# A change to a kernel

A Trainium2 kernel in raw Bass. Each change is traced through the code before it is run; then its result is given, and at the end why.

## The inputs

The reference program's inputs, by name, type and shape:

~~~text
L0_attn_h: float32 [8, 512, 256]
L0_attn_W0: float32 [256, 768]
L0_attn_W1: float32 [256, 768]
L0_ffn_centroids: float32 [8, 256]
L0_ffn_gamma: float32 [8, 256]
L0_ffn_beta: float32 [8, 256]
L0_ffn_W1: float32 [8, 1024, 256]
L0_ffn_b1: float32 [8, 1024]
L0_ffn_W2: float32 [8, 256, 1024]
L0_ffn_b2: float32 [8, 256]
L1_attn_xw: float32 [256]
L1_attn_rW: float32 [256, 256]
L1_attn_kW: float32 [256, 256]
L1_attn_vW: float32 [256, 256]
L1_attn_gW: float32 [256, 256]
L1_attn_r_la: float32 [64, 256]
L1_attn_r_lb: float32 [256, 64]
L1_attn_r_ll: float32 [256]
L1_attn_k_la: float32 [64, 256]
L1_attn_k_lb: float32 [256, 64]
L1_attn_k_ll: float32 [256]
L1_attn_v_la: float32 [64, 256]
L1_attn_v_lb: float32 [256, 64]
L1_attn_v_ll: float32 [256]
L1_attn_g_la: float32 [64, 256]
L1_attn_g_lb: float32 [256, 64]
L1_attn_g_ll: float32 [256]
L1_attn_d_la: float32 [64, 256]
L1_attn_d_lb: float32 [256, 64]
L1_attn_d_ll: float32 [256]
L1_attn_ln_w: float32 [16]
L1_attn_ln_b: float32 [16]
L1_attn_oW: float32 [256, 256]
L1_attn_init_state: float32 [16, 16, 16]
L1_attn_u: float32 [256]
L1_ffn_w_ln1: float32 [256]
L1_ffn_Wq: float32 [256, 1024]
L1_ffn_Wkva: float32 [256, 64]
L1_ffn_Wkvb: float32 [32, 512]
L1_ffn_Wo: float32 [1024, 256]
L1_ffn_w_ln2: float32 [256]
L1_ffn_Wgate: float32 [256, 8]
L1_ffn_expert_bias: float32 [8]
L1_ffn_Wg: float32 [8, 256, 128]
L1_ffn_Wu: float32 [8, 256, 128]
L1_ffn_Wd: float32 [8, 128, 256]
L1_ffn_sWg: float32 [1, 256, 128]
L1_ffn_sWu: float32 [1, 256, 128]
L1_ffn_sWd: float32 [1, 128, 256]
~~~

## The kernel

This version passes the check below. Parts that the changes do not touch are left out, as marked.

~~~python
from contextlib import ExitStack
import concourse.bass as bass
import numpy as np
from concourse import mybir
F32 = mybir.dt.float32
BF16 = mybir.dt.bfloat16
I32 = mybir.dt.int32
U32 = mybir.dt.uint32
ALU = mybir.AluOpType
ACT = mybir.ActivationFunctionType
X = mybir.AxisListType.X
P = 128
B, T, D = 8, 512, 256
NT = T // P
KD = D // P
# ... lines 16 to 25 left out
NH, ND, RD = 16, 32, 32
LORA = 64
# ... lines 28 to 45 left out
        at, n = CONST[name]
# ... lines 47 to 79 left out
    def __init__(self, tensor, at=0):
        self.tensor, self.at = tensor, at
# ... lines 82 to 108 left out
def phase_a(nc, io, dram, mem, spare, const, bank, w1s, w2s, pos_all, tile_expert, ffn_loaded):
    with ExitStack() as ctx:
        def sem(name):
            return ctx.enter_context(nc.semaphore("a_" + name))
# ... lines 113 to 202 left out
        def _(pe):
# ... lines 204 to 217 left out
            def unit(b, u):
                n, layer, m = UNIT_AT[b, u], u // 2, u % 2
                if n >= 2:
                    pe.wait_ge(gru_sig, 5 * (n - 2) + 5)
                    pe.wait_ge(gru_read, n - 1)
                if layer == 0:
                    pe.wait_ge(h0_done, KD * b + KD)
                else:
                    pe.wait_ge(h_ready, UNIT_AT[b, 1] + 1)
                if (b, u) == (0, 2):
                    pe.wait_ge(weights1_in, 16)
                for k in range(KD):
                    for q in range(3):
                        last = nc.tensor.matmul(bank[3 * (n % 2) + q][:, :], gru_w[layer][:, k, q * D + m * P:q * D + (m + 1) * P],
                                                source(b, u)[:, k, :], start=(k == 0), stop=(k == KD - 1))
                last.then_inc(gru_mm, 1)
# ... lines 234 to 281 left out
        def _(act):
# ... lines 283 to 288 left out
            def unit(b, u):
                n = UNIT_AT[b, u]
                act.wait_ge(gru_mm, n + 1)
                if n >= 2:
                    act.wait_ge(h_ready, n - 1)
                for x, (q, scale) in enumerate(((0, 1.0), (1, 1.0), (1, -1.0), (2, 1.0), (2, -1.0))):
                    nc.scalar.activation(sig[n % 2][x], bank[3 * (n % 2) + q][:, :], ACT.Sigmoid, scale=scale).then_inc(gru_sig, 1)
# ... lines 296 to 328 left out
        def _(v):
# ... lines 330 to 355 left out
            def unit(b, u):
                n = UNIT_AT[b, u]
                hidden = bank[3 * (n % 2)]
                s_hid, s_gate, s_rest, s_proj, kept = sig[n % 2]
                v.wait_ge(gru_sig, 5 * n + 1)
                nc.vector.scalar_tensor_tensor(s_hid, hidden[:, :], 0.5, s_hid, ALU.add, ALU.max).then_inc(gru_read, 1)
                v.wait_ge(gru_read, n + 1)
                v.wait_ge(gru_sig, 5 * n + 2)
                nc.vector.tensor_tensor(s_gate, s_hid, s_gate, ALU.mult).then_inc(gru_step, 1)
                v.wait_ge(gru_step, 2 * n + 1)
                v.wait_ge(gru_sig, 5 * n + 3)
                nc.vector.tensor_tensor_scan(s_hid, s_rest, s_gate, 0.0, ALU.mult, ALU.add).then_inc(gru_scan, 1)
                v.wait_ge(gru_scan, n + 1)
                v.wait_ge(gru_sig, 5 * n + 4)
                nc.vector.tensor_tensor(s_hid, s_hid, s_proj, ALU.mult).then_inc(gru_step, 1)
                v.wait_ge(gru_step, 2 * n + 2)
                if n > UNIT_AT[ROUTED, 0]:
                    v.wait_ge(gru_sig, 5 * n + 5)
                    nc.vector.tensor_tensor(kept, kept, source(b, u)[:, u % 2, :], ALU.mult).then_inc(kept_h, 1)
                v.wait_ge(kept_h, n + 1)
                if u < 2:
                    dst = h1[b % 2]
                else:
                    dst = h2
                    if b:
                        v.wait_ge(s_turned, 2 * b)
                nc.vector.tensor_tensor(dst[:, u % 2, :], s_hid, kept, ALU.add).then_inc(h_ready, 1)
# ... lines 383 to 462 left out
        def _(g):
# ... lines 464 to 468 left out
            def unit(b, u):
                n = UNIT_AT[b, u]
                if u < 2:
                    g.wait_ge(h0_done, KD * b + u + 1)
                else:
                    g.wait_ge(h_ready, UNIT_AT[b, u - 2] + 1)
                g.wait_ge(gru_sig, 5 * n + 5)
                nc.gpsimd.tensor_tensor(sig[n % 2][4], sig[n % 2][4], source(b, u)[:, u % 2, :], ALU.mult).then_inc(kept_h, 1)
# ... lines 477 to 494 left out
def phase_b(nc, io, dram, mem, const, bank, w1s, w2s, tile_expert, ffn_loaded, loads, weights_in):
    with ExitStack() as ctx:
        def sem(name):
            return ctx.enter_context(nc.semaphore("b_" + name))
# ... lines 499 to 646 left out
        def _(v):
# ... lines 648 to 684 left out
            def base(k, u):
                u = u % RING
                v.wait_ge(b2_in[u], 4 * k - (4 * u - 16))
                nc.vector.scalar_tensor_tensor(xs[u][:, 0:D], b2[u], xs[u][:, D:D + 1], xs[u][:, 0:D],
                                               ALU.mult, ALU.add).then_inc(base_done, 1)
# ... lines 690 to 723 left out
PAIRS = NH // 2
HGROUP = 4
GROUPS = NH // HGROUP
PSTEPS = PAIRS * NT
STEPS = NH * NT
GSTEPS = 2 * NT
CHUNKS = GROUPS * NT
INV_BANK = 3
UNITS = KD * HD
LAG = 2
PROBS = 2 * LAG
PRODS = 6
# ... lines 736 to 743 stand in the diff
    for n in range(AHEAD, STEPPED):
        parts += [("scan", n), ("outer", n + 1)]
    steps, at = [[] for _ in range(LAG)], 0
    for i in range(LAG, PSTEPS):
        n = 2 if i % NT == 0 and i > NT else 1
# ... lines 749 to 752 left out
PARTS = parts_by_step()
UNIT_STEP = [LAG] * AHEAD + [i for i in range(PSTEPS) for name, n in PARTS[i] if name == "scan"]
class Outputs:
    def __init__(self, table, banks, credit=1):
        self.at = {name: n for n, (name, _) in enumerate(table)}
# ... lines 758 to 762 left out
    def bank(self, name):
        return self.banks[self.at[name] % self.nbank]
# ... lines 765 to 767 left out
    def made(self, b, name):
        return self.n * b + (self.at[name] + 1)
    def read(self, b, name):
        mine = self.order[self.reader[name]]
        return len(mine) * b + (mine.index(name) + 1 + self.credit)
SECOND = 10320 + KD - HD * P // 2 + KD * 64 - NH * ND
QKV = "sp0 sp1 lat q2 q3 q4 q5 q6 q7".split()
# ... lines 775 to 777 left out
        ("xb0", "a"), ("xb1", "a"), ("pr_r0", "a"), ("pr_r1", "a"), ("ckv", "v"), ("q0", "v"), ("q1", "v"),
        ("pr_g0", "a"), ("pr_g1", "a")] + [(x, "v" if x[0] in "qs" else "a") for x in QKV])
def _experts():
    for e in range(ME + 2):
        if e <= ME:
# ... lines 783 to 792 stand in the diff
         "lb_w": top.take(3, D), "rkvg_w": {x: top.take(KD, D) for x in "rkvg"}, "kva_w": top.take(KD, 2 * (ND + RD)),
         "q_w": top.take(KD, NH * 64), "o_w": top.take(KD, D),
         "wo_w": top.take(NH // HGROUP, D), "gate_w": top.take(KD, ME), "gate_b": top.take(ME)}
    loads = [(w["tail"], io["const"][:, NCONST_A:NCONST]), (w["vecs"], io["vecs"][:, :]),
             (w["lb_w"], io["lbT"].rearrange("(g p) n -> p g n", p=P)),
             (w["wo_w"], io["Wo"].rearrange("(g p) n -> p g n", p=P)), (w["gate_b"], io["gate_b"][:, :].broadcast_to([P, ME]))]
    for dst, name in ([(w["la_w"], "laT"), (w["kva_w"], "kva2"), (w["q_w"], "L1_ffn_Wq"), (w["o_w"], "oWT"),
                       (w["gate_w"], "L1_ffn_Wgate")] + [(w["rkvg_w"][x], x + "WT") for x in "rkvg"]):
        loads.append((dst, io[name].rearrange("(k p) n -> p k n", p=P)))
    return w, loads
def phase_c(nc, io, dram, mem, const, psum, bank, pos_all, second, second_loads, weights_in, out):
    with ExitStack() as ctx:
        def sem(name):
            return ctx.enter_context(nc.semaphore("c_" + name))
        pre = Outputs(PRE, PRE_BANKS)
        post = Outputs(POST, POST_BANKS, credit=1)
        last_g, last_u = f"g{ME}", f"u{ME}"
        tail, vecs, la_w, lb_w, rkvg_w, q_w, kva_w, o_w, wo_w, gate_w, gate_b = (
            second[x] for x in "tail vecs la_w lb_w rkvg_w q_w kva_w o_w wo_w gate_w gate_b".split())
        def table(name):
            at = CONST[name][0] - NCONST_A
            return tail[:, at:at + CONST[name][1]]
        red = table("red").rearrange("p (g c) -> p g c", c=32)
        spread, mean_m, mask, cos, sin = (table(x) for x in ("spread", "mean", "mask", "cos", "sin"))
        VEC = {}
        at = 0
# ... lines 819 to 843 left out
        neg_max, row_sum, row_inv = mem.take(STEPS), mem.take(STEPS), mem.take(STEPS)
        row_inv_wide = mem.take(NT, P)
# ... lines 846 to 858 left out
        early = Arena(mem.tensor, turned_at)
# ... lines 860 to 865 left out
        early = Arena(mem.tensor, probs_at)
# ... lines 867 to 869 left out
        early = Arena(mem.tensor, prods_at)
        shuf = [early.take(T) for _ in range(2)]
        early = Arena(mem.tensor, qT_at)
        qn_w, kvb_w = early.take(GROUPS, D), early.take(GROUPS, ND)
        yT = [qT[:, 2 * i, :] for i in range(NH // HGROUP)]
        sq, inv = [proj["v"][:, 0, :], kv[0]], [proj["k"][:, 0, :], kv[1]]
        ready_b = sem("ready_b")
        vo_mm, q_mm, q_folded, vo_folded = sem("vo_mm"), sem("q_mm"), sem("q_folded"), sem("vo_folded")
# ... lines 878 to 884 left out
        made = sem("made")
        made2 = sem("made2")
        a_read, v_read = sem("a_read"), sem("v_read")
        a_read2, v_read2 = sem("a_read2"), sem("v_read2")
# ... lines 889 to 904 left out
        sq_done, inv_done, ln_step, o_done = (sem(x) for x in ("sq", "inv", "ln_step", "o_done"))
# ... lines 906 to 970 left out
        def _(pe):
            ident = const[:, 0:P]
            def begin(b, name, table, sems):
                old = table.before(name)
                if old is not None:
                    pe.wait_ge(sems[table.reader[old]], table.read(b, old))
            pre_read, post_read = {"a": a_read, "v": v_read}, {"a": a_read2, "v": v_read2, "h": hid_done}
            whole = bank[LAST_BANK]
            def product(b, name, pairs, rows=slice(0, P)):
                begin(b, name, pre, pre_read)
                dst = bank[pre.bank(name)]
                for n, (w, x) in enumerate(pairs):
                    last = nc.tensor.matmul(dst[rows, :], w, x, start=(n == 0), stop=(n == len(pairs) - 1))
                last.then_inc(made, 1)
            def turn(dst, src, name, b, table, sems, signal):
                begin(b, name, table, sems)
# ... lines 987 to 993 left out
            def lora_pair(b, x, z, th_tile):
                for m in range(KD):
# ... lines 996 to 1001 left out
                    last.then_inc(made, 2)
            def project(b, x):
                src = mix[x]
                pe.wait_ge(mixed, 10 * b + 2 * MIX_ORDER.index(x) + 2)
                for m in range(KD):
                    product(b, f"pr_{x}{m}", [(rkvg_w[x][:, k, m * P:(m + 1) * P], src[:, k, :]) for k in range(KD)])
            def query(b, i):
                product(b, f"q{i}", [(q_w[:, k, i * P:(i + 1) * P], xbT[:, k, :]) for k in range(KD)])
            def fold_values():
                for half in range(2):
                    for i in range(HGROUP):
                        rows = slice(ND * i, ND * i + ND)
                        for g in (2 * half, 2 * half + 1):
                            last = nc.tensor.matmul(bank[2 * half][rows, (g % 2) * D:(g % 2 + 1) * D], kvb_w[rows, g, :], wo_w[rows, g, :],
                                                    start=True, stop=True)
                    last.then_inc(vo_mm, 1)
            def fold_queries(pair):
                for i in (2 * pair, 2 * pair + 1):
                    rows = slice(ND * i, ND * i + ND)
                    for g in range(GROUPS):
                        for k in range(KD):
                            at = (g * KD + k) * ND
                            last = nc.tensor.matmul(bank[4 + i][:, at:at + ND], qn_w[rows, g, k * P:(k + 1) * P], kvb_w[rows, g, :],
                                                    start=True, stop=True)
                last.then_inc(q_mm, 1)
            def scores(b, i):
                p, qt = i // NT, i % NT
                n = (qt + 1) * P
                if i < LAG:
                    pe.wait_ge(v_read, pre.read(b, ("q3", "q5")[i]))
                if qt == 0:
                    pe.wait_ge(turned_q, 9 * b + (p + 2))
                if i >= LAG:
                    pe.wait_ge(s_exp, STEPS * b + 2 * (i - LAG) + 2)
                for half in range(2):
                    rows = slice(64 * half, 64 * half + 64)
                    nc.tensor.matmul(bank[2 * (i % LAG) + half][:, 0:n], qT[rows, p, qt * P:(qt + 1) * P], ckvT[rows, 0:n],
# ... lines 1039 to 1042 left out
            def turn_probs(b, i):
                qt = i % NT
                if i == 0:
                    pe.wait_ge(v_read, pre.read(b, "q7"))
                for half in range(2):
                    s = 2 * i + half
                    pe.wait_ge(s_exp, STEPS * b + (s + 1))
                    if s >= 2:
                        pe.wait_ge(s_keep, STEPS * b + (s - 1))
                    for kt in range(qt + 1):
                        last = nc.tensor.transpose(bank[5 + half][:, kt * P:(kt + 1) * P], probs[s % PROBS][:, kt * P:(kt + 1) * P], ident)
                    last.then_inc(s_turn, 1)
            def reduce_state(b, g):
                pe.wait_ge(prod_done, UNITS * b + (4 * g + 4))
                if g == 0:
                    pe.wait_ge(last_read, 4 * b + 1)
                elif g == 4:
                    pe.wait_ge(y_read, 2 * b + 1)
                for q in range(4):
                    last = nc.tensor.matmul(whole[32 * q:32 * q + 32, :], red[:, g % 4, :], prods[(4 * g + q + 2) % PRODS],
                                            start=(g % 4 == 0), stop=(g % 4 == 3))
                last.then_inc(red_mm, 1)
            def spread_inverse(b, g):
                pe.wait_ge(inv_wide, GROUPS * b + (g + 1))
                if g < GROUPS - 1:
                    pe.wait_ge(y_raw, GROUPS * b + (g + 1))
                else:
                    pe.wait_ge(s_exp, STEPS * b + STEPS)
# ... lines 1071 to 1073 left out
                last.then_inc(inv_mm, 1)
            def weigh_values(b, g, qt):
                pe.wait_ge(s_keep, STEPS * b + 2 * (GSTEPS * g + NT + qt + 1))
# ... lines 1077 to 1107 left out
            def before_attention(b, ended):
                pe.wait_ge(lerp_done, b + 1)
                def lora_a(name, at, n):
                    product(b, "la_" + name, [(la_w[:, k, at * LORA:(at + n) * LORA], lerp[:, k, :]) for k in range(KD)],
                            rows=slice(0, n * LORA))
# ... lines 1113 to 1115 left out
                pe.wait_ge(a_read, pre.read(b, "la_vk"))
                lora_pair(b, "v", "k", th[0])
                lora_a("d", 4, 1)
                pe.wait_ge(a_read, pre.read(b, "la_d"))
# ... lines 1120 to 1123 left out
                product(b, "la_dd", [(la_w[:, k, 4 * LORA:5 * LORA], mix["d"][:, k, :]) for k in range(KD)],
                        rows=slice(LORA, 2 * LORA))
                project(b, "k")
                pe.wait_ge(a_read, pre.read(b, "la_dd"))
# ... lines 1128 to 1134 left out
                pe.wait_ge(a_read, pre.read(b, "xb1"))
# ... lines 1136 to 1141 left out
                for name in QKV:
# ... lines 1143 to 1147 left out
                    elif name == "lat":
                        pe.wait_ge(turned_q, 9 * b + 1)
                        begin(b, name, pre, pre_read)
                        for kt in range(NT):
                            last = nc.tensor.matmul(bank[pre.bank(name)][:, kt * ND:(kt + 1) * ND], ckvT[0:ND, kt * P:(kt + 1) * P],
                                                    ident[0:ND, 0:ND], start=True, stop=True)
                        last.then_inc(made, 1)
                    else:
                        pe.wait_ge(ruk_done, 2 * b + 2)
                        product(b, name, [(spread, bonus[:, i, :])])
            full = slice(None), slice(0, T)
            def result(b, name, pairs, dst):
                begin(b, name, post, post_read)
                for n, (o, w, x, first, last_one) in enumerate(pairs):
                    last = nc.tensor.matmul(dst[o], w, x, start=first, stop=last_one)
                last.then_inc(made2, 1)
            def by_tokens(b, name, tiles, lhs, rhs, n):
# ... lines 1165 to 1213 stand in the diff
                            last = nc.tensor.transpose(bank[post.bank(f"xc{k}")][:, i * P:(i + 1) * P], xb[:, i, k * P:(k + 1) * P], ident)
                last.then_inc(made2, 2)
                pe.wait_ge(v_read2, post.read(b, "xc0"))
                pe.wait_ge(a_read2, post.read(b, "xc1"))
                result(b, "gate", [((slice(None), slice(i * ME, (i + 1) * ME)), xbT[:, k, i * P:(i + 1) * P], gate_w[:, k, :],
                                 k == 0, k == KD - 1) for i in range(NT) for k in range(KD)], bank[post.bank("gate")])
# ... lines 1220 to 1223 left out
                def down(e):
                    pe.wait_ge(hid_done, post.read(b, f"u{e}"))
# ... lines 1226 to 1229 left out
                for e in range(ME + 2):
                    if e <= ME:
                        up(e)
                    elif not final:
                        pe.wait_ge(a_read2, post.read(b, last_g))
                        pe.wait_ge(hid_done, post.read(b, last_u))
# ... lines 1236 to 1252 left out
            pe.wait_ge(vo_folded, 2)
# ... lines 1254 to 1265 left out
        def _(act):
# ... lines 1267 to 1271 left out
            def right_head(b):
                act.wait_ge(xn_turned, 2 * b + 2)
                nc.scalar.activation(xnT[:, 1, :], bank[post.bank(last_u)][:, :], ACT.Copy).then_inc(xnT_right, 1)
# ... lines 1275 to 1278 left out
            act.wait_ge(weights_in, 16 * NW)
            q_by_head = q_w.rearrange("p k (h c) -> p k h c", c=64)
            for k in range(KD):
                nc.scalar.activation(q_by_head[:, k, :, ND:64], q_by_head[:, k, :, ND:64], ACT.Copy, scale=0.125).then_inc(q_folded, 1)
            def fold_queries(pair):
                act.wait_ge(q_mm, pair + 1)
                for i in (2 * pair, 2 * pair + 1):
                    for k in range(KD):
                        src = bank[4 + i][:, 0:GROUPS * KD * ND].rearrange("p (g k c) -> p g k c", g=GROUPS, k=KD)
                        last = nc.scalar.activation(q_by_head[:, k, i:NH:HGROUP, 0:ND], src[:, :, k, :], ACT.Copy, scale=0.125)
                last.then_inc(q_folded, 1)
            square_head(0)
            right_head(0)
            fold_queries(0)
            fold_queries(1)
            def take(b, name, dst, func, **kw):
                act.wait_ge(made, pre.made(b, name))
                rows = slice(LORA, 2 * LORA) if name == "la_dd" else slice(0, dst.shape[0])
                return nc.scalar.activation(dst, bank[pre.bank(name)][rows, :], func, **kw)
            def take2(b, name, dst, func, **kw):
                act.wait_ge(made2, post.made(b, name))
                return nc.scalar.activation(dst, bank[post.bank(name)][:, :], func, **kw)
# ... lines 1301 to 1303 left out
            def before_attention(b, ended):
                def copy(x):
                    for m in range(KD):
                        take(b, f"pr_{x}{m}", proj[x][:, m, :], ACT.Copy).then_inc(a_read, 1)
# ... lines 1308 to 1315 left out
                for m in range(KD):
                    take(b, f"lb_w{m}", proj["w"][:, m, :], ACT.Exp, bias=VEC["ll_w"][:, m:m + 1]).then_inc(a_read, 1)
                    act.wait_ge(a_read, pre.read(b, f"lb_w{m}"))
                    nc.scalar.activation(proj["w"][:, m, :], proj["w"][:, m, :], ACT.Exp, scale=-1.0).then_inc(w_step, 1)
                for k in range(KD):
                    take(b, f"xb{k}", xbT[:, k, :], ACT.Copy, scale=VEC["w_ln1"][:, k:k + 1]).then_inc(a_read, 1)
# ... lines 1322 to 1326 left out
                nc.scalar.activation(x2, s_in, ACT.Copy).then_inc(x2_kept, 1)
                act.wait_ge(made, pre.made(b, "lat"))
                nc.scalar.activation(lat_tok.rearrange("p t c -> p (t c)"), bank[pre.bank("lat")][:, 0:NT * ND], ACT.Copy).then_inc(a_read, 1)
            def attention(b):
                def exp(s):
                    i, half = s // 2, s % 2
                    n = (i % NT + 1) * P
                    act.wait_ge(s_max, PSTEPS * b + (i + 1))
                    if s >= PROBS:
                        act.wait_ge(s_turn, STEPS * b + (s - PROBS + 1))
                    nc.scalar.activation(probs[s % PROBS][:, 0:n], bank[2 * (i % LAG) + half][:, 0:n], ACT.Exp, bias=neg_max[:, s:s + 1],
                                         accum_out=row_sum[:, s:s + 1]).then_inc(s_exp, 1)
                def keep(s):
                    i, half = s // 2, s % 2
                    h, qt = 2 * (i // NT) + half, i % NT
                    act.wait_ge(s_turn, STEPS * b + (s + 1))
                    if h >= HGROUP and h % HGROUP == 0:
                        act.wait_ge(pv_mm, CHUNKS * b + (NT * (h // HGROUP - 1) + qt + 1) + CHUNKS)
# ... lines 1345 to 1372 stand in the diff
                    last.then_inc(ssq2_done, 1)
                    act.wait_ge(ssq2_done, 2 * b + half + 1)
                    nc.scalar.activation(root[:, at], ssq[:, at], ACT.Sqrt, scale=1.0 / D, bias=eps_d[:, 0:1]).then_inc(ms2_done, 1)
                act.wait_ge(v_read2, post.read(b, "var0"))
                nc.scalar.activation(inv[0], inv[0], ACT.Sqrt).then_inc(inv_done, 1)
                take2(b, "xc1", xbT[:, 1, :], ACT.Copy, scale=VEC["w_ln2"][:, 1:2]).then_inc(a_read2, 1)
            def experts(b, final):
# ... lines 1380 to 1385 left out
                for e in range(2, ME + 1):
                    act.wait_ge(hid_done, post.read(b, f"u{e - 2}"))
# ... lines 1388 to 1392 left out
                act.wait_ge(v_read2, post.read(b, f"d{ME}b"))
# ... lines 1394 to 1404 left out
        def _(v):
            v.sem_inc(v_read, 1)
            v.sem_inc(v_read2, 1)
# ... lines 1408 to 1416 left out
            def head_sum(b):
                v.wait_ge(x2_step, 4 * b + 1)
                nc.vector.tensor_tensor(s_in, x_in, s_in, ALU.add).then_inc(x2_step, 1)
# ... lines 1420 to 1436 left out
            def head_rms(b):
                v.wait_ge(ssq_done, b + 1)
                nc.vector.tensor_scalar(ssq, ssq, 1.0 / D, EPS, ALU.mult, ALU.add).then_inc(ms_done, 1)
# ... lines 1440 to 1443 left out
            def head_lerp(b):
                v.wait_ge(xn_turned, 2 * b + 1)
                nc.vector.tensor_copy(xnT[:, 0, :], bank[post.bank(last_g)][:, :]).then_inc(xnT_left, 1)
# ... lines 1447 to 1451 left out
                for k in range(KD):
                    last = nc.vector.scalar_tensor_tensor(lerp[:, k, :], dxT[:, k, :], VEC["xw"][:, k:k + 1], xnT[:, k, :],
                                                          ALU.mult, ALU.add)
# ... lines 1455 to 1460 left out
            head_stats(0)
            head_norm(0)
            head_lerp(0)
            head_rms(0)
            for half in range(2):
                v.wait_ge(vo_mm, half + 1)
                nc.vector.tensor_copy(wo_w[:, 2 * half:2 * half + 2, :],
                                      bank[2 * half][:, :].rearrange("p (g c) -> p g c", g=2)).then_inc(vo_folded, 1)
            swap = [i ^ 1 for i in range(32)]
            def center_last(b):
                v.wait_ge(last_mm, 4 * b + 1)
                nc.vector.tensor_tensor(y[:, 1, :], y[:, 1, :], whole[:, :], ALU.subtract).then_inc(last_read, 1)
            def var_last(b):
                v.wait_ge(last_mm, 4 * b + 2)
                nc.vector.tensor_scalar_add(inv[1], whole[:, :], EPS).then_inc(last_read, 1)
# ... lines 1476 to 1481 left out
            def ln_affine(b, m):
                v.wait_ge(ln_step, 6 * b + 3 * m + 2)
                nc.vector.tensor_scalar(y[:, m, :], y[:, m, :], VEC["ln_w"], VEC["ln_b"], ALU.mult, ALU.add).then_inc(ln_step, 1)
# ... lines 1485 to 1494 left out
            def residual(b):
                v.wait_ge(last_read, 4 * b + 1 + 4)
                v.wait_ge(x2_kept, b + 1)
                nc.vector.tensor_tensor(acc, x2, acc, ALU.add).then_inc(out_ready, 1)
            def highest(b, i):
                n = (i % NT + 1) * P
                v.wait_ge(s_mm, PSTEPS * b + (i + 1))
# ... lines 1502 to 1504 left out
            def invert(b, g):
                v.wait_ge(s_exp, STEPS * b + 2 * GSTEPS * (g + 1))
                at = slice(2 * GSTEPS * g, 2 * GSTEPS * (g + 1))
                nc.vector.reciprocal(row_inv[:, at].rearrange("p (t q h) -> p q t h", q=2, h=2),
                                     row_sum[:, at].rearrange("p (q t h) -> p q t h", q=2, h=2)).then_inc(s_inv, 1)
            def outer(b, n):
                v.wait_ge(copy_in[n % COPIES], 16 * (UNITS // COPIES) * b + 16 * (n // COPIES + 1))
                if n >= 2:
                    v.wait_ge(scan_done, UNITS * b + n - 1)
                nc.vector.tensor_tensor(kv[n % 2], copies[n % COPIES], proj["k"][:, n // HD, :], ALU.mult).then_inc(kv_done, 1)
            def scan(b, n):
                m, j = n // HD, n % HD
                v.wait_ge(kv_done, UNITS * b + (n + 1) + COPIES)
                if n >= STATES:
                    v.wait_ge(prod_done, UNITS * b + (n - STATES + 1))
                nc.vector.tensor_tensor_scan(state[n % STATES][:, 1:T + 1], proj["w"][:, m, :], kv[n % 2],
                                             VEC["init"][:, m * HD + j:m * HD + j + 1], ALU.mult, ALU.add).then_inc(scan_done, 1)
            def unit(b, n, ahead=1):
                scan(b, n)
                if n + ahead < UNITS:
                    outer(b, n + ahead)
# ... lines 1526 to 1528 left out
            def scale_values(b, g):
                v.wait_ge(inv_mm, GROUPS * b + (g + 1))
                if g < GROUPS - 1:
                    nc.vector.tensor_tensor(yT[g], yT[g], bank[7][:, :], ALU.mult).then_inc(y_out, 1)
                else:
                    v.wait_ge(y_raw, GROUPS * b + GROUPS)
                    nc.vector.tensor_tensor(yT[g], yT[g], bank[INV_BANK][:, :], ALU.mult).then_inc(y_out, 1)
            def before_attention(b, ended):
                def blend(name):
                    x, m = name[0], int(name[1])
                    v.wait_ge(made, pre.made(b, "lb_" + name))
                    nc.vector.scalar_tensor_tensor(mix[x][:, m, :], bank[pre.bank("lb_" + name)][:, :], VEC["ll_" + x][:, m:m + 1],
                                                   dxT[:, m, :], ALU.add, ALU.mult).then_inc(v_read, 1)
# ... lines 1542 to 1554 left out
                v.wait_ge(a_read, pre.read(b, "pr_k1"))
# ... lines 1556 to 1561 left out
                def rotate(n):
                    name, rows = ("ckv", P) if n == 0 else (f"q{n - 1}", P)
                    dst = ckvT if n == 0 else qT[:, n - 1, :]
                    src = bank[pre.bank(name)]
                    v.wait_ge(made, pre.made(b, name))
                    if n >= 2:
                        v.wait_ge(turned_q, 9 * b + (n - 1))
                    nc.vector.tensor_tensor(dst[0:rows, :], src[0:rows, :], cos[0:rows, :], ALU.mult).then_inc(rope_step, 1)
                    nc.vector.stream_shuffle(shuf[n % 2][0:rows, :], src[0:rows, :], swap).then_inc(v_read, 1)
                    if n in BY_DVE:
                        v.wait_ge(v_read, pre.read(b, name))
                        nc.vector.tensor_tensor(shuf[n % 2][0:rows, :], shuf[n % 2][0:rows, :], sin[0:rows, :], ALU.mult).then_inc(rope_dve, 1)
                outer(b, 2)
                scan(b, 1)
                v.wait_ge(a_read, pre.read(b, "pr_r1"))
                for m in range(KD):
                    state_input(m)
# ... lines 1579 to 1594 stand in the diff
                v.wait_ge(w_step, 2 * b + 2)
            def attention(b):
                def center():
                    v.wait_ge(made2, post.made(b, "mean0"))
                    nc.vector.tensor_tensor(y[:, 0, :], y[:, 0, :], bank[post.bank("mean0")][:, :], ALU.subtract).then_inc(v_read2, 1)
                for i in range(PSTEPS + LAG):
                    if LAG <= i < PSTEPS:
                        highest(b, i)
                    if i >= GSTEPS + 1 and (i - GSTEPS - 1) % GSTEPS == 0:
                        invert(b, (i - GSTEPS - 1) // GSTEPS)
                    for name, n in PARTS[i] if i < PSTEPS else []:
                        (scan if name == "scan" else outer)(b, n)
                    if i >= GSTEPS + 5 and (i - GSTEPS - 5) % GSTEPS == 0:
# ... lines 1608 to 1625 stand in the diff
                    v.wait_ge(rms2_done, 2 * b + half + 1)
# ... lines 1627 to 1637 stand in the diff
                def wide(t):
                    return t.rearrange("p (t o) -> p t o", o=1).broadcast_to([P, NT, ME])
                v.wait_ge(made2, post.made(b, "gate"))
                bias = gate_b.rearrange("p (o e) -> p o e", o=1).broadcast_to([P, NT, ME])
                nc.vector.tensor_tensor(logits, bank[post.bank("gate")][:, 0:NT * ME].rearrange("p (t e) -> p t e", e=ME), bias,
                                        ALU.add).then_inc(v_read2, 1)
                v.wait_ge(v_read2, post.read(b, "gate"))
                tstep = Steps(10 * b)
                best, where = (routs[0], routs[1]), (routs[2], routs[3])
                for n in range(2):
# ... lines 1648 to 1652 left out
                    nc.vector.scalar_tensor_tensor(hot, hot, -float(ME), iota, ALU.mult, ALU.add).then_inc(top_step, 1)
# ... lines 1654 to 1658 left out
                    if n == 0:
                        nc.vector.scalar_tensor_tensor(logits, hot, -3.0e38, logits, ALU.mult, ALU.add).then_inc(comb_in, 1)
# ... lines 1661 to 1663 left out
                nc.vector.tensor_scalar(routs[5], routs[4], -0.5, 0.5, ALU.mult, ALU.add).then_inc(comb_done, 1)
                nc.vector.tensor_scalar(routs[4], routs[4], 0.5, 0.5, ALU.mult, ALU.add).then_inc(comb_done, 1)
# ... lines 1666 to 1669 left out
                nc.vector.tensor_tensor(route[2], route[0], route[1], ALU.add).then_inc(comb_done, 1)
                v.wait_ge(comb_done, 5 * b + 5)
                def hidden(e):
                    v.wait_ge(a_read2, post.read(b, f"g{e}"))
                    v.wait_ge(made2, post.made(b, f"u{e}"))
# ... lines 1675 to 1694 left out
                for e in range(ME + 1):
                    if e < ME:
                        hidden(e + 1)
                    for half, name in enumerate("ab"):
# ... lines 1699 to 1703 left out
                        for i in (2 * half, 2 * half + 1):
                            src = bank[post.bank(f"d{e}{name}")][:, (i % 2) * D:(i % 2 + 1) * D]
# ... lines 1706 to 1708 left out
                        last.then_inc(v_read2, 1)
# ... lines 1710 to 1726 left out
        def _(g):
# ... lines 1728 to 1742 left out
            def product(b, n):
                m = n // HD
                if n == STATES:
                    g.wait_ge(turned_q, 9 * b + 9)
                g.wait_ge(init_in[n % STATES], 16 * (UNITS // STATES) * b + 16 * (n // STATES + 1))
                g.wait_ge(scan_done, UNITS * b + (n + 1))
                if n >= PRODS:
                    g.wait_ge(red_mm, 8 * b + (n - PRODS) // 4 + 1)
                nc.gpsimd.tensor_tensor(prods[(n + 2) % PRODS], state[n % STATES][:, 0:T], proj["r"][:, m, :], ALU.mult).then_inc(prod_done, 1)
            def before_attention(b):
                for n, x in enumerate(MIX_ORDER):
                    for m in range(KD):
                        g.wait_ge(v_read, pre.read(b, f"lb_{x}{m}"))
                        nc.gpsimd.tensor_tensor(mix[x][:, m, :], mix[x][:, m, :], xnT[:, m, :], ALU.add).then_inc(mixed, 1)
# ... lines 1757 to 1764 stand in the diff
                        g.wait_ge(rope_dve, len(BY_DVE) * b + (BY_DVE.index(n) + 1))
                    else:
                        g.wait_ge(v_read, pre.read(b, name))
                        nc.gpsimd.tensor_tensor(shuf[n % 2][0:rows, :], shuf[n % 2][0:rows, :], sin[0:rows, :], ALU.mult).then_inc(rope_mul, 1)
                        by_pool = [k for k in range(1 + NH // 2) if k not in BY_DVE]
                        g.wait_ge(rope_mul, len(by_pool) * b + (by_pool.index(n) + 1))
                    nc.gpsimd.tensor_tensor(dst[0:rows, :], dst[0:rows, :], shuf[n % 2][0:rows, :], ALU.add).then_inc(turned_q, 1)
            def attention(b):
                def widen(gr):
                    g.wait_ge(s_inv, GROUPS * b + (gr + 1))
                    if gr:
                        g.wait_ge(inv_mm, GROUPS * b + gr)
                    one = const[:, CONST["ones"][0]:CONST["ones"][0] + ND].rearrange("p (o c) -> p o c", o=1)
                    nc.gpsimd.tensor_tensor(row_inv_wide.rearrange("p t (h c) -> p (t h) c", c=ND),
                                            row_inv[:, 2 * GSTEPS * gr:2 * GSTEPS * (gr + 1)].rearrange("p (n o) -> p n o", o=1)
                                            .broadcast_to([P, 2 * GSTEPS, ND]),
                                            one.broadcast_to([P, 2 * GSTEPS, ND]), ALU.mult).then_inc(inv_wide, 1)
                for i in range(PSTEPS):
                    if i > GSTEPS and i % GSTEPS == 1:
# ... lines 1784 to 1793 stand in the diff
                if not final:
                    g.wait_ge(pv_mm, CHUNKS * b + 2 * CHUNKS)
                    gather(b + 1)
                for n in range(EARLY + 3, UNITS):
                    product(b, n)
# ... lines 1799 to 1801 left out
                nc.gpsimd.tensor_tensor(sq[1], y[:, 1, :], y[:, 1, :], ALU.mult).then_inc(sq_done, 1)
# ... lines 1803 to 1817 left out
def build(nc, io, out):
    with ExitStack() as ctx:
# ... lines 1820 to 1826 left out
        psum = ctx.enter_context(nc.psum_tensor("bank", [P, 8 * 512], F32))
        bank = [psum[:, i * 512:(i + 1) * 512] for i in range(8)]
# ... lines 1829 to 1864 left out
    both = np.concatenate([order, P + order])
# ... lines 1866 to 1897 left out
~~~

## The check

Each version is built for the chip and then run in the instruction-level simulator with its race detector on. The run must end, and the outputs must be finite and agree with the reference within bounds. A version can fail by a data race, a semaphore race, a deadlock, NaN or inf, wrong values, a read of memory that it has not written, or a refusal by the build. The simulator fills memory that was never written with NaN and refuses most reads of bytes that still belong to an earlier tile.

## Change 1, to the kernel above

~~~diff
--- before.py
+++ after.py
@@ -736,8 +736,8 @@
 COPIES = 4
 STATES = 4
 EARLY = 24
-STEPPED = 20
-AHEAD = 2
+STEPPED = 22
+AHEAD = 4
 BY_DVE = (0, 3, 5, 7)
 def parts_by_step():
     parts = []
@@ -783,10 +783,12 @@
             yield from ((f"g{e}", "a"), (f"u{e}", "h"))
         if e:
             yield from ((f"d{e - 1}a", "v"), (f"d{e - 1}b", "v"))
-POST = ([("mean0", "v"), ("wo0", "v"), ("wo1", "v"), ("var0", "v"), ("xc0", "v"), ("xc1", "a"), ("gate", "v")]
+POST = ([("mean0", "v"), ("wo0", "v"), ("wo1", "v"), ("var0", "v"), ("wo2", "v"), ("wo3", "v"), ("xc0", "v"), ("xc1", "a"),
+         ("gate", "v")]
         + list(_experts()))
 PRE_BANKS = [3, 5, 6, 7, 0, 1, 2]
-POST_BANKS = [2, 0, 1, 3, 5, 6, 7]
+POST_BANKS = [0, 1, 2, 3, 5, 6, 7]
+WO_BANKS = [1, 5]
 LAST_BANK = 4
 def second_weights(top, io):
     w = {"tail": top.take(NCONST - NCONST_A), "vecs": top.take(io["vecs"].shape[1]), "la_w": top.take(KD, 5 * LORA),
@@ -1165,49 +1167,49 @@
                 result(b, name, [((slice(None), slice((i % 2) * D, (i % 2 + 1) * D)), lhs(i, c), rhs(c), c == 0, c == n - 1)
                               for i in tiles for c in range(n)], bank[post.bank(name)])
             def attention(b):
-                def wo(half, odd, groups):
-                    dst = bank[post.bank(f"wo{half}")]
-                    i = 2 * half + odd
+                def wo(i, groups):
+                    if groups[0] == 0:
+                        begin(b, f"wo{i}", post, post_read)
                     for c in groups:
-                        last = nc.tensor.matmul(dst[:, odd * D:(odd + 1) * D], yT[c][:, i * P:(i + 1) * P], wo_w[:, c, :],
+                        last = nc.tensor.matmul(bank[post.bank(f"wo{i}")][:, 0:D], yT[c][:, i * P:(i + 1) * P], wo_w[:, c, :],
                                                 start=(c == 0), stop=(c == GROUPS - 1))
-                    if odd:
-                        last.then_inc(made2, 1)
+                    return last
+                early = range(GROUPS - 1)
                 for i in range(LAG, PSTEPS + LAG + 1):
                     if i < PSTEPS:
                         scores(b, i)
-                    if i == PSTEPS + LAG:
+                    if i == PSTEPS + 1:
                         pe.wait_ge(y_read, 2 * b + 1)
-                        pe.wait_ge(s_exp, STEPS * b + STEPS)
                         result(b, "mean0", [(full, mean_m, y[:, 0, :], True, True)], bank[post.bank("mean0")])
+                        pe.wait_ge(y_out, GROUPS * b + GROUPS - 1)
+                        wo(0, early)
+                        turn_probs(b, i - LAG)
                     done = i - LAG - 1
                     if done >= 0 and done % GSTEPS >= NT:
                         weigh_values(b, done // GSTEPS, done % NT)
-                    if i < PSTEPS + LAG:
+                    if i < PSTEPS + 1:
                         turn_probs(b, i - LAG)
                     if i >= GSTEPS + 4 and (i - GSTEPS - 4) % GSTEPS == 0:
                         spread_inverse(b, (i - GSTEPS - 4) // GSTEPS)
                     for g in range(STEPPED // 4):
                         if i == UNIT_STEP[4 * g + 3] + 3:
                             reduce_state(b, g)
-                for g in range(STEPPED // 4):
-                    if UNIT_STEP[4 * g + 3] + 3 > PSTEPS + LAG:
-                        reduce_state(b, g)
-                pe.wait_ge(y_out, GROUPS * b + GROUPS - 1)
-                wo(0, 0, range(GROUPS - 1))
-                wo(1, 0, range(GROUPS - 1))
                 spread_inverse(b, GROUPS - 1)
+                for i in range(1, NT):
+                    wo(i, early)
                 pe.wait_ge(y_out, GROUPS * b + GROUPS)
-                for half in range(2):
-                    wo(half, 0, [GROUPS - 1])
-                    wo(half, 1, range(GROUPS))
+                wo(0, [GROUPS - 1])
+                wo(1, [GROUPS - 1]).then_inc(made2, 2)
                 pe.wait_ge(sq_done, 2 * b + 1)
                 result(b, "var0", [(full, mean_m, sq[0], True, True)], bank[post.bank("var0")])
-                reduce_state(b, STEPPED // 4)
+                wo(2, [GROUPS - 1])
+                wo(3, [GROUPS - 1]).then_inc(made2, 2)
             def experts(b, final):
                 for k in range(KD):
                     begin(b, f"xc{k}", post, post_read)
                 for half in range(2):
+                    if half:
+                        reduce_state(b, STEPPED // 4)
                     pe.wait_ge(xc_done, 2 * b + half + 1)
                     for k in range(KD):
                         for i in (2 * half, 2 * half + 1):
@@ -1345,28 +1347,31 @@
                     nc.scalar.activation(turned[h % HGROUP][:, 0:qt + 1, qt * P:(qt + 1) * P],
                                          bank[5 + half][:, 0:(qt + 1) * P].rearrange("p (k c) -> p k c", c=P),
                                          ACT.Copy).then_inc(s_keep, 1)
+                def widen_last():
+                    act.wait_ge(s_inv, GROUPS * b + GROUPS)
+                    act.wait_ge(inv_mm, GROUPS * b + GROUPS - 1)
+                    nc.scalar.activation(row_inv_wide.rearrange("p t (h c) -> p (t h) c", c=ND),
+                                         row_inv[:, 2 * GSTEPS * (GROUPS - 1):2 * GSTEPS * GROUPS].rearrange("p (n o) -> p n o", o=1)
+                                         .broadcast_to([P, 2 * GSTEPS, ND]), ACT.Copy).then_inc(inv_wide, 1)
                 act.wait_ge(x2_kept, b + 1)
                 for i in range(PSTEPS + LAG):
                     if i >= GSTEPS + 3 and (i - GSTEPS - 3) % GSTEPS == 0:
                         g = (i - GSTEPS - 3) // GSTEPS
                         act.wait_ge(pv_mm, CHUNKS * b + NT * (g + 1) + CHUNKS)
                         nc.scalar.activation(yT[g], bank[7][:, :], ACT.Copy).then_inc(y_raw, 1)
+                    if i == PSTEPS + LAG - 1:
+                        widen_last()
                     if LAG <= i < PSTEPS + LAG:
                         keep(2 * (i - LAG))
                         keep(2 * (i - LAG) + 1)
                     if i < PSTEPS:
                         exp(2 * i)
                         exp(2 * i + 1)
-                act.wait_ge(s_inv, GROUPS * b + GROUPS)
-                act.wait_ge(inv_mm, GROUPS * b + GROUPS - 1)
-                nc.scalar.activation(row_inv_wide.rearrange("p t (h c) -> p (t h) c", c=ND),
-                                     row_inv[:, 2 * GSTEPS * (GROUPS - 1):2 * GSTEPS * GROUPS].rearrange("p (n o) -> p n o", o=1)
-                                     .broadcast_to([P, 2 * GSTEPS, ND]), ACT.Copy).then_inc(inv_wide, 1)
                 act.wait_ge(pv_mm, CHUNKS * b + 2 * CHUNKS)
                 nc.scalar.activation(yT[GROUPS - 1], bank[7][:, :], ACT.Copy).then_inc(y_raw, 1)
                 nc.scalar.activation(root, eps_d, ACT.Sqrt)
                 for half in range(2):
-                    act.wait_ge(v_read2, post.read(b, f"wo{half}"))
+                    act.wait_ge(v_read2, post.read(b, f"wo{2 * half + 1}"))
                     at = slice(2 * half, 2 * half + 2)
                     for i in (2 * half, 2 * half + 1):
                         last = nc.scalar.activation(xb[:, i, :], xn[:, i, :], ACT.Square, accum_out=ssq[:, i:i + 1])
@@ -1579,16 +1584,20 @@
                 rotate(0)
                 rotate(1)
                 rotate(2)
+                outer(b, 3)
                 if ended is not None:
                     gate_rows(ended, 1)
                     residual(ended)
+                scan(b, 2)
                 for name in QKV:
                     m = int(name[-1]) if name != "lat" else 0
+                    if name == "q2":
+                        unit(b, AHEAD - 1)
                     if name[0] == "s":
                         v.wait_ge(made, pre.made(b, name))
                         v.wait_ge(a_read, pre.read(b, f"pr_v{m}"))
                         nc.vector.tensor_tensor(bonus[:, m, :], bank[pre.bank(name)][:, :], proj["v"][:, m, :], ALU.mult).then_inc(v_read, 1)
-                    elif name[0] == "q":
+                    if name[0] == "q":
                         rotate(m + 1)
                         if name in ("q5", "q6"):
                             highest(b, m - 5)
@@ -1608,18 +1617,16 @@
                         scale_values(b, (i - GSTEPS - 5) // GSTEPS)
                     if i == UNIT_STEP[HD - 1] + 5:
                         read_out(b, 0)
-                for n in range(STEPPED, EARLY - 1):
-                    unit(b, n)
+                center()
+                unit(b, STEPPED)
+                scale_values(b, GROUPS - 1)
                 scan(b, EARLY - 1)
-                scale_values(b, GROUPS - 1)
-                center()
-                outer(b, EARLY)
-                unit(b, EARLY)
-                for half in range(2):
-                    v.wait_ge(made2, post.made(b, f"wo{half}"))
+                def add_rows(half):
+                    v.wait_ge(made2, post.made(b, f"wo{2 * half + 1}"))
+                    at = 512 * WO_BANKS[half]
                     nc.vector.tensor_tensor(xn[:, 2 * half:2 * half + 2, :], xn[:, 2 * half:2 * half + 2, :],
-                                            bank[post.bank(f"wo{half}")][:, :].rearrange("p (i d) -> p i d", i=2), ALU.add).then_inc(v_read2, 1)
-                for half in range(2):
+                                            psum[:, at:at + 1024].rearrange("p (i c) -> p i c", i=2)[:, :, 0:D], ALU.add).then_inc(v_read2, 2)
+                def norm_rows(half):
                     at = slice(2 * half, 2 * half + 2)
                     v.wait_ge(ms2_done, 2 * b + half + 1)
                     nc.vector.reciprocal(rms[:, at], root[:, at]).then_inc(rms2_done, 1)
@@ -1627,11 +1634,18 @@
                     for i in (2 * half, 2 * half + 1):
                         last = nc.vector.tensor_scalar_mul(xb[:, i, :], xn[:, i, :], rms[:, i:i + 1])
                     last.then_inc(xc_done, 1)
+                add_rows(0)
+                outer(b, EARLY)
+                norm_rows(0)
                 v.wait_ge(made2, post.made(b, "var0"))
                 nc.vector.tensor_scalar_add(inv[0], bank[post.bank("var0")][:, :], EPS).then_inc(v_read2, 1)
+                add_rows(1)
+                scan(b, EARLY)
+                norm_rows(1)
                 v.wait_ge(made2, post.made(b, "xc0"))
                 nc.vector.tensor_scalar_mul(xbT[:, 0, :], bank[post.bank("xc0")][:, :], VEC["w_ln2"][:, 0:1]).then_inc(v_read2, 1)
             def experts(b, final):
+                outer(b, EARLY + 1)
                 unit(b, EARLY + 1)
                 unit(b, EARLY + 2)
                 iota = const[:, CONST["iota"][0]:CONST["iota"][0] + ME].rearrange("p (o e) -> p o e", o=1).broadcast_to([P, NT, ME])
@@ -1757,8 +1771,11 @@
                 for n in range(1 + NH // 2):
                     if n == 1:
                         g.wait_ge(a_read, pre.read(b, "pr_r1"))
-                        for k in range(AHEAD):
-                            product(b, k)
+                        product(b, 0)
+                        product(b, 1)
+                    elif n == 3:
+                        product(b, 2)
+                        product(b, 3)
                     name, rows = ("ckv", P) if n == 0 else (f"q{n - 1}", P)
                     dst = ckvT if n == 0 else qT[:, n - 1, :]
                     if n in BY_DVE:
@@ -1784,10 +1801,10 @@
                         widen(i // GSTEPS - 1)
                     for n in [n for n in range(AHEAD, STEPPED) if UNIT_STEP[n] == i]:
                         product(b, n)
+                g.wait_ge(v_read2, post.read(b, "mean0"))
+                nc.gpsimd.tensor_tensor(sq[0], y[:, 0, :], y[:, 0, :], ALU.mult).then_inc(sq_done, 1)
                 for n in range(STEPPED, EARLY + 1):
                     product(b, n)
-                g.wait_ge(v_read2, post.read(b, "mean0"))
-                nc.gpsimd.tensor_tensor(sq[0], y[:, 0, :], y[:, 0, :], ALU.mult).then_inc(sq_done, 1)
             def experts(b, final):
                 product(b, EARLY + 1)
                 product(b, EARLY + 2)
~~~

### Trace

1. The hunks in order:
 - Constants: `STEPPED` 20 to 22, `AHEAD` 2 to 4.
 - `POST` gains `wo2`, `wo3`; `POST_BANKS` is reordered; `WO_BANKS` is new.
 - PE attention: `wo` per row tile, `mean0` moved to i = PSTEPS+1, a fallback loop of `reduce_state` removed, group 5's reduction moved into `experts`.
 - ACT: `widen_last` moved before the last `keep`; the waits now name `wo1`, `wo3`.
 - DVE before attention: `outer(3)`, `scan(2)`, `unit(3)` added.
 - DVE attention: `center`, the units, `add_rows` and `norm_rows` reordered; `outer(25)` moved to `experts`.
 - Pool: products 2 and 3 at n = 3; `sq[0]` before products 22 to 24.

2. Schedule. `PSTEPS` = 32, `LAG` = 2. The parts are scans 4..21 with their outers, 36 in all, as scans 2..19 gave before. Steps 2..31 take 30, plus one extra at 8, 12, 16, 20, 24 and 28: 36 exactly. Scan 15 falls at step 20, scan 19 at 27, scan 21 at 30. `reduce_state` group 0 comes at 2+3 = 5 and group 4 at 30. Does the removed loop drop a group? PE runs i to 34, so all five are met inside it.

3. DVE before attention. `outer(2)`, `scan(1)`, `outer(3)`, `scan(2)`, then `unit(3)` gives `scan(3)`, `outer(4)`. `outer(3)` writes `kv[1]` after `scan_done` 2; `outer(4)` writes `kv[0]` after `scan_done` 3, so each has its reader behind it. Products 2 and 3 write `prods[4]` and `prods[5]`; `shuf` occupies the first two T-wide slots of that arena, and product 4, slot 0, still waits for `turned_q` 9b+9. Can Pool and DVE block each other? Pool at n = 3 needs `scan_done` 4; DVE issues `unit(3)` before `rotate(3)`, which needs only `turned_q` 9b+2. No cycle. The `elif` turned `if` changes no branch for `sp`, `lat` or `q`.

4. Output banks. `mean0`..`gate` have indices 0..8, hence banks 0, 1, 2, 3, 5, 6, 7, 0, 1. At i = 33 `mean0` takes bank 0 and `wo(0)` bank 1, last used by scores(30). Was their exp finished? `turn_probs(30)`, at i = 32, waited for `s_exp` 62, which covers both. `turn_probs(31)` waits for 64 before `wo1` takes bank 2. Banks 5 and 6 pass to `wo2`, `wo3` after weigh_values(3,3) waited for `s_keep` 64. `var0` takes bank 3 after `y_out` 4, set by the DVE reader of that inverse. These handovers close.

5. Counts. `made2` rises by 1, 2, 1, 2 for `mean0`, `wo1`, `var0`, `wo3`. `v_read2` rises 1, 2, 1, 2 in the same table order, since DVE reads `var0` before `add_rows(1)`. With one credit, ACT's waits are 4 and 7 in the first batch, which DVE reaches. `psum[:, 512:1536]` and `psum[:, 2560:3584]` are banks 1,2 and 5,6; the view is [128, 2, 256], one PSUM input to DVE, legal by the Trainium skill's PSUM page.

6. The tail on DVE: `unit(22)` makes kv 23, then `scan(23)`, `outer(24)` into `kv[0]`, `inv[0]` written, `scan(24)`. Is `inv[0]` the same bytes as `kv[0]`? The assignment `sq, inv = [proj["v"][:, 0, :], kv[0]], [proj["k"][:, 0, :], kv[1]]` gives `inv[0]` = `proj["k"][:, 0, :]` and `sq[1]` = `kv[0]`. So `scan(24)` reads intact data. Group 5 needs `prod_done` 24, products 0..23, and `scan(23)` precedes `norm_rows`; no cycle.

7. ACT: `widen_last` at i = 33 needs `s_inv` 4, set by DVE's invert at its i = 33, and `inv_mm` 3, from PE i = 28. The exps 62 and 63 were issued at ACT i = 31. It does not block `keep(62)` for ever.

8. The table also fixes the banks of `last_g` and `last_u`, used by name at the head of the phase: `head_lerp` reads `bank[post.bank(last_g)]` and `right_head` reads `bank[post.bank(last_u)]`. `_experts` puts `g{ME}` at 7+4·ME now, against 5+4·ME before, and `u{ME}` one later. `ME` is on a left-out line. With ME = 8 the old indices 37 and 38 give slots 2 and 3 of `[2, 0, 1, 3, 5, 6, 7]`: banks 1 and 3.

9. Who shares the head? `fold_values` writes `bank[2 * half]`, banks 0 and 2; `fold_queries` writes `bank[4 + i]`, banks 4..7. Banks 1 and 3 are exactly the two left free, which supports ME = 8, though it remains an inference. The new indices 39 and 40 are slots 4 and 5 of `[0, 1, 2, 3, 5, 6, 7]`: banks 5 and 6. Those are banks of `fold_queries(0)` and `fold_queries(1)`.

10. Does a printed line order the two uses? Neither fold function contains a wait. ACT's queue runs `square_head(0)`, `right_head(0)`, `fold_queries(0)`, `fold_queries(1)`.
 - If PE folds first, the head transposes overwrite banks 5 and 6 before ACT copies the folds. A PE wait for those copies would deadlock, as ACT stands in `right_head` waiting for `xn_turned`.
 - If PE transposes first, the folds write banks 5 and 6 while DVE and ACT may still be reading the transposes, unless PE waits on `xnT_left` and `xnT_right`.
 The PE start, around lines 1236 to 1265, is left out; the printed `vo_folded` wait concerns banks 0 and 2. The Trainium skill's PSUM page says that a TensorE write and another engine's access to one bank and quadrant together is a collision error, not an arbitration.

11. The batch changeover is milder: `d8a`, `d8b` land in banks 1 and 2, last in the order of `PRE_BANKS`, and the visible waits on `last_g` and `last_u` still guard the expert outputs before a later head.

12. Weighing: the attention rework closes on counts and banks. The one open place is the unannounced move of the head's transposes from banks apart from the folds to banks 5 and 6, with no printed wait between them. It would be met at the very start of the phase, before any attention. The forecast is an unordered PSUM access, tempered by the hidden `ME` and PE preamble.

Verdict before the run: it fails with a data race (chance of passing: 36 in 100).

### Result

The version failed with a data race.

~~~text
PsumBankConflict: PSUM bank conflict (core 0): Activation READ(bank) and the earlier PE WRITE(bank) both use PSUM bank 6, partitions 0-31, and nothing orders them: the earlier instruction is PE instruction #1448 and engine Activation is only synchronized with PE instructions through #1440.
Prior Instruction I-5179 :  PE Matmult out=[dt.float32@bank_set+3296:[[4096, 128], [1, 32]]] in=[dt.float32@arena_set+3432375:[[53200, 32], [1, 32]], dt.float32@arena_set+3432151:[[53200, 32], [1, 128]]] start_tensor_calc=True stop_tensor_calc=True tile_size=(32, 128) tile_position=(64, 0) 
Current Instruction I-13228 : ACT Activation wait:S[c_xn_turned]>=2 out=[dt.float32@arena_set+34263:[[53200, 128], [1, 512]]] in=[dt.float32@bank_set+3072:[[4096, 128], [1, 512]], 0, 1, 0] func=ActivationFunctionType.Copy  update:S[c_xnT_right]++1
~~~

## Trying a fix

Steps 9 and 10 found it: the fold for i = 2 (tile row 64, `bank[4 + i]`) writes bank 6 at #1448, while `right_head` reads it, ordered only through #1440. Separate banks are needed; a PE wait alone risks deadlock. Banks 1 and 3 are free; bank 5 has the same slip.

~~~diff
--- before.py
+++ after.py
@@ -790,4 +790,5 @@
 POST_BANKS = [0, 1, 2, 3, 5, 6, 7]
 WO_BANKS = [1, 5]
+FOLD_BANKS = [4, 1, 3, 7]
 LAST_BANK = 4
 def second_weights(top, io):
@@ -1024,5 +1025,5 @@
                         for k in range(KD):
                             at = (g * KD + k) * ND
-                            last = nc.tensor.matmul(bank[4 + i][:, at:at + ND], qn_w[rows, g, k * P:(k + 1) * P], kvb_w[rows, g, :],
+                            last = nc.tensor.matmul(bank[FOLD_BANKS[i]][:, at:at + ND], qn_w[rows, g, k * P:(k + 1) * P], kvb_w[rows, g, :],
                                                     start=True, stop=True)
                 last.then_inc(q_mm, 1)
@@ -1110,4 +1111,5 @@
             def before_attention(b, ended):
                 pe.wait_ge(lerp_done, b + 1)
+                pe.wait_ge(q_folded, KD + 2)
                 def lora_a(name, at, n):
                     product(b, "la_" + name, [(la_w[:, k, at * LORA:(at + n) * LORA], lerp[:, k, :]) for k in range(KD)],
@@ -1287,5 +1289,5 @@
                 for i in (2 * pair, 2 * pair + 1):
                     for k in range(KD):
-                        src = bank[4 + i][:, 0:GROUPS * KD * ND].rearrange("p (g k c) -> p g k c", g=GROUPS, k=KD)
+                        src = bank[FOLD_BANKS[i]][:, 0:GROUPS * KD * ND].rearrange("p (g k c) -> p g k c", g=GROUPS, k=KD)
                         last = nc.scalar.activation(q_by_head[:, k, i:NH:HGROUP, 0:ND], src[:, :, k, :], ACT.Copy, scale=0.125)
                 last.then_inc(q_folded, 1)
~~~

Folds now use banks 4, 1, 3 and 7, apart from `fold_values` (0, 2) and the head (5, 6), whichever PE issues first. The first entry of `PRE_BANKS` is 3, so the new wait for `q_folded` 4, two scalings plus one increment for each of the two fold pairs, keeps the first product off a fold still being read. ACT reaches that count before its first `take`, so no cycle appears. The reordered attention tail, never reached before, is the remaining risk. Chance of passing: 73 in 100.

The patched version passed the check.

The run confirms that separate banks clear the fault. It does not show that `pe.wait_ge(q_folded, KD + 2)` is needed; whether another wait already covers the fold moved to bank 3 rests on left-out lines. "A PE wait alone risks deadlock" holds for folds issued before the transposes; the reported fold came after, so for it a PE wait on `xnT_right` before the fold would also have given an order, and "Separate banks are needed" says too much there. `FOLD_BANKS` stays fixed, so another change of `POST` could collide again. The patched version was not run on a chip.

## Why change 1 failed

The deciding rule is that of the bank conflict: two engines may not use one PSUM bank in the same 32-partition quadrant without an order between them. By the Trainium skill's PSUM page, a TensorE write and a ScalarE read on one bank and quadrant together raise a collision error, and such reads mostly return wrong data. A chip could give wrong values when the two overlap, and also when the fold lands before the read, because it overwrites the first 256 columns of the transposes (not run). Before the change the heads sat in banks 1 and 3, which neither fold uses; no printed wait protected them.

The trace in hindsight. The forecast was right, by steps 8 to 10, which hold. Step 9's `ME` = 8 was an inference, and step 10 left the PE order open. The result settles both as far as needed: `ME` is 1 more than a multiple of 7, which puts the heads in the banks that step 9 names, and PE issued the reported fold after the transposes.

Bank 5 is likewise shared by the `last_g` head and `fold_queries(0)`; their order on PE is left out, and no message shows a fault there. The patched version clears both banks. It also passes with the reordered attention tail, as the trace's counts led one to expect.

To carry over. When a table that assigns PSUM banks by index modulo its length gains entries or is reordered, recompute the bank of every name looked up elsewhere, and compare it with code that still uses fixed bank numbers nearby.
